# A change to a kernel

A Trainium2 kernel in raw Bass. Each change is traced through the code before it is run; then its result is given, and at the end why.

## The inputs

From the reference program:

~~~python
kernel_name = 'mk_conv_seq_d2_conv_nchw64_d1e6c0'
~~~

The reference program's inputs, by name, type and shape:

~~~text
x: float32 [16, 64, 128, 128]
L0_conv_lpf: float32 [7]
L1_conv_fg_w1: float32 [16, 64]
L1_conv_fg_w2: float32 [64, 16]
L1_conv_q_w: float32 [64, 64]
L1_conv_q_b: float32 [64]
L1_conv_sr1_w: float32 [64, 64, 8, 8]
L1_conv_sr1_b: float32 [64]
L1_conv_ln1_g: float32 [64]
L1_conv_ln1_b: float32 [64]
L1_conv_kv1_w: float32 [64, 128]
L1_conv_kv1_b: float32 [128]
L1_conv_sr2_w: float32 [64, 64, 16, 16]
L1_conv_sr2_b: float32 [64]
L1_conv_ln2_g: float32 [64]
L1_conv_ln2_b: float32 [64]
L1_conv_kv2_w: float32 [64, 128]
L1_conv_kv2_b: float32 [128]
L1_conv_dw_w: float32 [64, 1, 3, 3]
L1_conv_proj_w: float32 [64, 64]
L1_conv_proj_b: float32 [64]
~~~

## The kernel

This version passes the check below. Parts that the changes do not touch are left out, as marked.

~~~python
from contextlib import ExitStack
import numpy as np
import concourse.bass as bass
from concourse import mybir
F32 = mybir.dt.float32
BF16 = mybir.dt.bfloat16
ALU = mybir.AluOpType
ACT = mybir.ActivationFunctionType
AX = mybir.AxisListType
B, C, S = 16, 64, 128
NPIX = S * S
HALF = NPIX // 2
RANK = NPIX // 2
KH = 65
CK = 87
STEPS = 26
WAITS = 4
ORDER = [*range(33, 65), *range(33), *range(65, 128)]
AHEAD = 2
NP = 4
CUTS = [HALF * i // NP for i in range(NP + 1)]
MIDS = [a + int(0.44 * (b - a)) for a, b in zip(CUTS, CUTS[1:])]
SIGNED = sum(b - m for m, b in zip(MIDS, CUTS[1:]))
REMW = np.array([61, 62, 63, 64, 65, 66, 125, 126, 127])
REMY = np.array([128, 129, 130, 131, 132, 256, 257, 258, 259, 260])
BIG = 1.0e30
SMALL = {}
_off = 0
for _n, _w in (("ident", 128), ("pair", 128), ("ones64", 64), ("cdft", 128), ("sdft", 128), ("nsdft", 128),
               ("fdft", 128), ("edft", 128), ("swap", 128), ("phalf", 128),
               ("ut", 261), ("dt", 384), ("d0", 64), ("d1", 64), ("ur", 80), ("w1", 32), ("w2", 128), ("qw", 128), ("qb", 1),
               ("sr1b", 1), ("sr2b", 1), ("ln1g", 1), ("ln1b", 1), ("ln2g", 1), ("ln2b", 1),
               ("kv1w", 128), ("kv2w", 128), ("k1b", 1), ("v1b", 1), ("k2b", 1), ("v2b", 1),
               ("dw", 9), ("pw", 128)):
    SMALL[_n] = (_off, _w)
    _off += _w
NSMALL = _off
class Queue:
    def __init__(self, sem):
        self.sem, self.count, self.ops, self.seen = sem, 0, [], {}
    def wait(self, *tokens):
        for t in tokens:
            if t is not None and self.seen.get(t[0], 0) < t[1]:
                self.seen[t[0]] = t[1]
                self.ops.append(lambda e, t=t: e.wait_ge(t[0], t[1]))
    def do(self, fn, *tokens, inc=True):
        self.wait(*tokens)
        if not inc:
            self.ops.append(fn)
            return None
        self.count += 1
        self.ops.append(lambda e: fn(e).then_inc(self.sem, 1))
        return (self.sem, self.count)
    def dma(self, sem, n, out, in_, *tokens):
        self.wait(*tokens)
        self.ops.append(lambda e: e.dma_start(out, in_).then_inc(sem, 16))
        return (sem, 16 * n)
    def run(self, e):
        for op in self.ops:
            op(e)
def program(nc, xa, xb, lev, msel, xh, small, sr1w, sr2w, restw, out, nb=B):
    ctx = ExitStack()
    with ctx:
        def sb(name, shape, dt=F32):
            return ctx.enter_context(nc.sbuf_tensor(name, shape, dt))
        def sem(name):
            return ctx.enter_context(nc.semaphore(name))
        cst = sb("cst", [128, NSMALL])
        R5 = sb("R5", [128, 2048])
        R6 = sb("R6", [128, 8192])
        R1 = sb("R1", [128, 10240])
        R2 = sb("R2", [128, 8448])
        Z = sb("Z", [128, C, S])
        R4 = sb("R4", [128, 8448])
        W = sb("Wk", [128, 3072])
# ... lines 76 to 80 left out
        KST = sb("KST", [104, 4, 320], BF16)
        identb = sb("identb", [128, 128], BF16)
        ps = ctx.enter_context(nc.psum_tensor("ps", [128, 8, 512], F32))
        def c(name, rows=128):
            o, w = SMALL[name]
            return cst[0:rows, o:o + w]
# ... lines 87 to 91 left out
        XH = [(R4, R2)[k // 4][:, o:o + 1024].rearrange("p (c w) -> p c w", c=8)
              for k, o in enumerate([0, 1024, 2048, 3072, 4352, 5376, 6400, 7424])]
        RE = R1[:, 0:C * KH].rearrange("p (c k) -> p c k", c=C)
        IM = R1[:, C * KH:2 * C * KH].rearrange("p (c k) -> p c k", c=C)
        MAG = R4[:, 0:66 * C].rearrange("p (k c) -> p k c", c=C)
        GATE = R4[:, 66 * C:132 * C].rearrange("p (k c) -> p k c", c=C)
        MAGT = R2[:, 0:33 * 128]
        HID = R2[0:32, 33 * 128:66 * 128]
        XF = R2[:, 0:S * C].rearrange("p (w c) -> p w c", c=C)
        XFT = R4[:, 0:64 * S].rearrange("p (v h) -> p v h", h=S)
        PB = R1[:, :].rearrange("p (b k n) -> p b k n", b=2, k=10)
        T1 = [W[:, 261 * i:261 * i + 261] for i in range(2)]
        Y = [W[:, 522 + 522 * i:1044 + 522 * i].rearrange("p (j n) -> p j n", j=2) for i in range(2)]
        VT = [W[:, 1566 + 261 * i:1827 + 261 * i] for i in range(2)]
        YR = [W[0:80, 2088 + 261 * i:2349 + 261 * i] for i in range(2)]
        T1R = W[0:72, 2610:2871]
        dr = R4[0:80, 7296:8320].rearrange("p (k n) -> p k n", k=8)
        XR = [W[:, 2872 + 72 * i:2944 + 72 * i].rearrange("p (g w) -> p g w", g=8) for i in range(2)]
        V = [R4[0:CK, 4224 + 1536 * i:5760 + 1536 * i].rearrange("p (i g n) -> p i g n", i=3, g=4) for i in range(2)]
        S1 = [W[:, 512 * i:512 * i + 512].rearrange("p (g k) -> p g k", g=4) for i in range(2)]
        SQR = [W[:, 1024 + 260 * i:1284 + 260 * i].rearrange("p (g k) -> p g k", g=4) for i in range(2)]
        SQI = [W[:, 1544 + 260 * i:1804 + 260 * i].rearrange("p (g k) -> p g k", g=4) for i in range(2)]
        A1 = [W[:, 512 * i:512 * i + 512].rearrange("p (g k) -> p g k", g=4) for i in range(2)]
        A2 = [W[:, 1024 + 512 * i:1536 + 512 * i].rearrange("p (g k) -> p g k", g=4) for i in range(2)]
        RR = [W[:, 2048 + 512 * i:2560 + 512 * i] for i in range(2)]
        XS, XQ, XN, KK = (R2[0:64, 320 * i:320 * i + 320] for i in range(4))
        VS = R2[0:64, 1280:1664]
        KS = R2[0:64, 1664:2144].bitcast(BF16).rearrange("p (l k) -> p l k", l=3)
        VX = R2[:, 2944:3328].rearrange("p (b k) -> p b k", b=12)
        XP = R2[:, 2944:3264]
        VP1 = R2[0:64, 2144:2468].rearrange("p (a b) -> p a b", a=18)
        VP2 = R2[0:64, 2468:2568].rearrange("p (a b) -> p a b", a=10)
        QL = R2[:, 3328:4352].bitcast(BF16)
        TAP1 = R1[:, 0:2048].rearrange("p (t o) -> p t o", o=64)
        TAP2 = R1[:, 2048:10240].rearrange("p (t o) -> p t o", o=64)
        QH = R5[:, 0:1024].bitcast(BF16)
        QM = R5[:, 1024:2048].bitcast(BF16)
        QS = [R6[0:104, 4096 * i:4096 * i + 4096].bitcast(BF16)
              .rearrange("p (h n) -> p h n", h=4) for i in range(2)]
        QS.append(R2[0:104, 4352:8448].bitcast(BF16).rearrange("p (h n) -> p h n", h=4))
        MX = [R2[:, 2576 + 16 * i:2592 + 16 * i].rearrange("p (a b) -> p a b", a=4) for i in range(2)]
        M8 = [R2[:, 2608 + 16 * i:2624 + 16 * i].bitcast(BF16).rearrange("p (a b c) -> p a b c", a=4, c=2)
              for i in range(2)]
        RD = [R2[:, 2640 + 16 * i:2656 + 16 * i].rearrange("p (a b) -> p a b", a=4) for i in range(2)]
        RX = [R2[:, 512 * i:512 * i + 512] for i in range(2)]
        MR = [W[0:8, 2560 + 256 * i:2816 + 256 * i].bitcast(BF16) for i in range(2)]
        OR = [W[:, 512 * i:512 * i + 512] for i in range(2)]
        ON = W[:, 1024:1536]
        RS = [W[:, 1536 + 512 * i:2048 + 512 * i] for i in range(2)]
# ... lines 141 to 147 left out
        sems = [sem("s_pe"), sem("s_act"), sem("s_dve"), sem("s_pool")]
        def queues():
            return [Queue(x) for x in sems] + [Queue(None)]
        def load_next(sp, it, half, *after):
            src = (xa, xb)[half][bass.ds(it, 1), :, :, :].rearrange("a c t n -> (a t) c n")
            for t in range(2):
                tok = sp.dma(s_xc[half], t + 1, xc[64 * t:64 * t + 64, 4096 * half:4096 * half + 4096], src[t, :, :], *after)
            return tok
        def load_image(sp, it, k, *after):
            xr = xh[bass.ds(it, 1), :, :].rearrange("a h n -> (a h) n")
            return sp.dma(s_xh[k], 1, XH[k].rearrange("p c w -> p (c w)"), xr[:, 1024 * k:1024 * k + 1024], *after)
        def add_median(pool, k, *after):
            return pool.do(lambda e: e.tensor_tensor(
                XH[k], XH[k], sB[:, 8 * k:8 * k + 8].unsqueeze(2).to_broadcast([128, 8, 128]), ALU.add), *after)
        def load_rest(sp, *after):
            return sp.dma(s_dr, 1, R4[0:80, 7296:8320], restw, *after)
        def median(pe, act, dve, pool, t_xc, bank, bk, after):
# ... lines 165 to 185 left out
            for k in range(STEPS):
                mid = mids[:, k % 2:k % 2 + 1]
                b = dve.do(lambda e, k=k, mid=mid: e.tensor_tensor(mid, lo, hs[:, k + 1:k + 2], ALU.add), a, a2, up)
                for i in range(NP):
                    o0, o1, o2 = CUTS[i], MIDS[i], CUTS[i + 1]
                    a = dve.do(lambda e, i=i, o0=o0, o1=o1, mid=mid: e.tensor_scalar(
                        junk[:, 0:o1 - o0], xc[:, o0:o1], mid, None, ALU.is_le, ALU.add, accum_out=cnt[:, i:i + 1]),
                        b, *t_xc, after, free, a)
                    s_ = act.do(lambda e, i=i, o1=o1, o2=o2, mid=mid: e.activation(
                        junka[:, 0:o2 - o1], xc[:, o1:o2], ACT.Sign, bias=mid, scale=-1.0,
                        accum_out=cnt[:, NP + i:NP + i + 1]), b, *t_xc, after, free, s_)
                    if i == 0 and up is not None:
                        up = dve.do(lambda e: e.tensor_tensor(hi, hi, lift, ALU.min), up)
                    yield
                pe.do(lambda e: e.matmul(P0(NP), lhsT=c("pair"), rhs=cnt[:, 0:NP], start=True, stop=False),
                      a, s_, bk[0], inc=False)
                free = p = pe.do(lambda e: e.matmul(P0(NP), lhsT=c("phalf"), rhs=cnt[:, NP:2 * NP], start=False, stop=True))
                a = bk[0] = dve.do(lambda e: e.tensor_reduce(g, P0(NP), axis=AX.X, op=ALU.add), p)
# ... lines 204 to 225 left out
            a = dve.do(lambda e: e.tensor_reduce(pm[:, 0:1], mm, axis=AX.X, op=ALU.min), a)
            sw = pe.do(lambda e: e.transpose(ps[0:1, bank, 384:512], pm[:, 0:1], c("ident")), a, bk[0])
            a = bk[0] = dve.do(lambda e: e.tensor_copy(row[:, :], ps[0:1, bank, 384:512]), sw)
            a = dve.do(lambda e: e.tensor_tensor(row[:, 0:64], row[:, 0:64], row[:, 64:128], ALU.min), a)
# ... lines 230 to 237 left out
            a = dve.do(lambda e: e.tensor_scalar(q, q, -1.0, 0.0, ALU.mult, ALU.max), a)
            a = dve.do(lambda e: e.tensor_scalar(dg, c("ident", 64)[:, 0:64], q, None, ALU.mult), a)
            yield
            p = pe.do(lambda e: e.matmul(ps[:, bank, 448:512], lhsT=ones[:, :], rhs=dg, start=True, stop=True), a, bk[0])
            bk[0] = dve.do(lambda e: e.tensor_copy(sB[:, :], ps[:, bank, 448:512]), p)
            done.append(bk[0])
        done = []
        def loop(it):
# ... lines 246 to 248 left out
            BA, BC, BT = [0], [3, 4], [5]
            fA, fC, fT, fB, fD = [None] * len(BA), [None] * len(BC), [None] * len(BT), None, None
            bk7 = [None]
            tX, tA, tB, tC, tV, tZ, tR = {}, {}, {}, {}, {}, {}, {}
            freeT, freeY, freeV, freeVT, freeYR = [None] * 2, [None] * 2, [None] * 2, [None] * 2, [None] * 2
            done.clear()
            med = median(pe, act, dve, pool, t_xc, 7, bk7, None)
            def slot(n=1):
                for _ in range(n if open_[0] else 0):
                    next(med, None)
            def rest_in(r):
                k = r % 2
                for w0, w1, o in ((61, 67, 0), (125, 128, 6)):
                    tX[r] = pool.do(lambda e, w0=w0, w1=w1, o=o: e.tensor_copy(
                        XR[k][:, :, o:o + w1 - w0], XH[r][:, :, w0:w1]), tR.get(r - 2))
            def rest_up(r):
                p = pe.do(lambda e: e.matmul(ps[0:72, 7, 0:261], lhsT=XR[r % 2].rearrange("p g w -> p (g w)"), rhs=ut,
                                             start=True, stop=True), tX[r], bk7[0])
                bk7[0] = tR[r] = dve.do(lambda e: e.tensor_copy(T1R, ps[0:72, 7, 0:261]), p, tR.get(r - 1))
            def rest_up2(r):
                p = pe.do(lambda e: e.matmul(ps[0:80, 7, 0:261], lhsT=c("ur", 72), rhs=T1R, start=True, stop=True),
                          tR[r], bk7[0])
                bk7[0] = tR[r] = act.do(lambda e: e.activation(YR[r % 2], ps[0:80, 7, 0:261], ACT.Relu, scale=4.0),
                                        p, freeYR[r % 2])
            open_ = [False]
            for n in range(C + 6):
                open_[0] = n >= WAITS
                if n % 8 == 0 and n < C:
                    rest_in(n // 8)
                if n < C:
# ... lines 279 to 284 left out
                if 0 <= m < C:
                    k, vb, x = m % 2, (m // 4) % 2, m % len(BT)
                    for i in range(3):
                        p = pe.do(lambda e, i=i, k=k, x=x: e.transpose(ps[0:CK, BT[x], 128 * i:128 * i + 128],
                                                                       VT[k][:, CK * i:CK * i + CK], c("ident")),
                                  tC[m], fT[x], inc=i == 2)
                    freeVT[k] = p
                    tV[m] = fT[x] = dve.do(lambda e, m=m, vb=vb, x=x: e.tensor_copy(
                        V[vb][:, :, m % 4, :], ps[0:CK, BT[x], 0:384].rearrange("p (i n) -> p i n", i=3)), p, freeV[vb])
                m = n - 1
                if 0 <= m < C:
# ... lines 296 to 298 left out
                    for j in range(2):
                        p = pe.do(lambda e, j=j, k=k: e.matmul(ps[:, 1 + j, 0:261], lhsT=ut[:, 128 * j:128 * j + 128],
                                                               rhs=T1[k], start=True, stop=True), tA[m], fB, inc=j == 1)
                    freeT[k] = p
                    tB[m] = fB = act.do(lambda e, k=k: e.activation(Y[k], ps[:, 1:3, 0:261], ACT.Relu, scale=4.0),
# ... lines 304 to 307 left out
                m = n - 5
                if 0 <= m < C and m % 4 == 3:
                    gq, vb = m // 4, (m // 4) % 2
                    for i in range(3):
                        p = pe.do(lambda e, i=i, vb=vb: e.matmul(ps[:, 6, :], lhsT=dt[:, i, :], rhs=V[vb][:, i, :, :],
                                                                 start=i == 0, stop=i == 2), tV[m], fD, inc=i == 2)
                    freeV[vb] = p
                    tZ[gq] = fD = dve.do(lambda e, gq=gq: e.tensor_copy(
                        Z[:, 4 * gq:4 * gq + 4, :], ps[:, 6, :].rearrange("p (g w) -> p g w", g=4)), p, (s_out, 16))
                m = n - 2
                if 0 <= m < C:
                    k, r, x = m % 2, m // 8, m % len(BC)
                    for j in range(2):
                        o = slice(64 * j, 64 * j + 64)
                        pe.do(lambda e, k=k, j=j, o=o, x=x: e.matmul(ps[o, BC[x], 0:261], lhsT=c(f"d{j}"), rhs=Y[k][:, j, :],
                                                                start=True, stop=False), tB[m], tR[r], fC[x], inc=False)
                    for j in range(2):
                        o = slice(64 * j, 64 * j + 64)
                        p = pe.do(lambda e, k=k, m=m, r=r, o=o, x=x: e.matmul(ps[o, BC[x], 0:261], lhsT=dr[:, m % 8, o], rhs=YR[r % 2],
                                                                         start=False, stop=True), inc=j == 1)
                    freeY[k] = p
                    if m % 8 == 7:
                        freeYR[r % 2] = p
                    tC[m] = fC[x] = dve.do(lambda e, k=k, x=x: e.tensor_copy(VT[k], ps[:, BC[x], 0:261]), p, freeVT[k])
                slot(1 if n % 3 else 0)
            last_of = {1: fB, 2: fB, 6: fD, **dict(zip(BA, fA)), **dict(zip(BC, fC)), **dict(zip(BT, fT))}
            f1, fr, fi = ([last_of[b], last_of[b + 1]] for b in (0, 2, 4))
            lD = last_of[6]
# ... lines 336 to 338 left out
            for n in range(17):
                slot(1)
                if n < 16:
                    k = n % 2
                    for i in range(4):
                        p = pe.do(lambda e, n=n, i=i, k=k: e.matmul(
                            ps[:, k, 128 * i:128 * i + 128], lhsT=Z[:, 4 * n + i, :], rhs=c("fdft"),
                            start=True, stop=True), tZ[n], f1[k], inc=i == 3)
                    tS[n] = f1[k] = dve.do(lambda e, k=k: e.tensor_copy(
                        S1[k], ps[:, k, :].rearrange("p (g k) -> p g k", g=4)), p, freeS[k], freeT[0], freeT[1], freeY[0], freeY[1], freeVT[0], freeVT[1])
                m = n - 1
                if m >= 0:
# ... lines 351 to 353 left out
                    pe.do(lambda e, k=k, pr=pr: e.matmul(pr, lhsT=c("cdft"), rhs=S1[k][:, :, 0:65],
                                                         start=True, stop=False), tS[m], fr[k], fi[k], inc=False)
                    p1 = pe.do(lambda e, k=k, pr=pr: e.matmul(pr[:, :, 1:64], lhsT=c("sdft"), rhs=S1[k][:, :, 65:128],
                                                              start=False, stop=True))
                    pe.do(lambda e, k=k, pi=pi: e.matmul(pi, lhsT=c("nsdft"), rhs=S1[k][:, :, 0:65],
                                                         start=True, stop=False), inc=False)
                    p2 = pe.do(lambda e, k=k, pi=pi: e.matmul(pi[:, :, 1:64], lhsT=c("cdft"), rhs=S1[k][:, :, 65:128],
                                                              start=False, stop=True))
# ... lines 362 to 375 left out
            for grp in range(9):
                k = grp % 2
                np_ = 4 if grp < 8 else 1
                for i in range(np_):
                    p = pe.do(lambda e, grp=grp, i=i, k=k: e.transpose(
                        ps[:, 5 + k, 128 * i:128 * i + 128],
                        MAG[:, 2 * (4 * grp + i):2 * (4 * grp + i) + 2, :].rearrange("p k c -> p (k c)"),
                        c("ident")), tq, mz, bk[k], inc=i == np_ - 1)
                bk[k] = dve.do(lambda e, grp=grp, np_=np_, k=k: e.tensor_copy(
                    MAGT[:, 512 * grp:512 * grp + 128 * np_], ps[:, 5 + k, 0:128 * np_]), p, freeT[0], freeT[1], tX[7])
                tT.append(bk[k])
            lT = bk
            bk = [f1[0], f1[1]]
            tH = []
            for grp in range(9):
# ... lines 391 to 394 left out
                bk[k] = act.do(lambda e, grp=grp, k=k, w=w: e.activation(HID[:, 512 * grp:512 * grp + w],
                                                                         ps[0:32, k, 0:w], ACT.Gelu), p)
                tH.append(bk[k])
                slot(1)
            lH = bk
            bk = [fr[0], fr[1]]
            tG = None
            for grp in range(9):
                k, np_ = grp % 2, 4 if grp < 8 else 1
                for i in range(np_):
                    pp = 4 * grp + i
                    p = pe.do(lambda e, pp=pp, i=i, k=k: e.matmul(
                        ps[:, 2 + k, 128 * i:128 * i + 128], lhsT=HID[:, 128 * pp:128 * pp + 128], rhs=c("w2", 32),
                        start=True, stop=True), tH[grp], bk[k], inc=i == np_ - 1)
                tG = bk[k] = act.do(lambda e, grp=grp, np_=np_, k=k: e.activation(
                    GATE[:, 8 * grp:8 * grp + 2 * np_, :].rearrange("p k c -> p (k c)"),
# ... lines 411 to 418 left out
            for n in range(18):
# ... lines 420 to 425 left out
                    a3 = pool.do(lambda e, k=k, s4=s4: e.tensor_tensor(A1[k][:, :, 65:128], IM[:, s4, 1:64],
                                                                       gt[:, s4, 1:64], ALU.mult), tG, freeA[k], tI[n])
                    a4 = pool.do(lambda e, k=k, s4=s4: e.tensor_tensor(A2[k][:, :, 65:128], RE[:, s4, 1:64],
                                                                       gt[:, s4, 1:64], ALU.mult), tR[n])
                    tP[n] = (a1, a2, a3, a4)
                    if n == 7:
                        t_w1 = sp.dma(s_w1, 1, TAP1[:, :, :], sr1w, *tP[7])
                        t_w2[1] = sp.dma(s_w2[1], 1, TAP2[:, 33:65, :], sr2w[:, 33:65, :])
                m = n - 1
                if 0 <= m < 16:
                    k = m % 2
                    for i in range(4):
                        o = ps[:, k, 128 * i:128 * i + 128]
                        pe.do(lambda e, o=o, i=i, k=k: e.matmul(o, lhsT=A1[k][:, i, :], rhs=c("cdft"),
                                                                start=True, stop=False), *tP[m], bI[k], inc=False)
                        p = pe.do(lambda e, o=o, i=i, k=k: e.matmul(o, lhsT=A2[k][:, i, :], rhs=c("sdft"),
                                                                    start=False, stop=True), inc=i == 3)
                    freeA[k] = p
                    tRR[m] = bI[k] = act.do(lambda e, k=k: e.activation(RR[k], ps[:, k, :], ACT.Copy), p, freeR[k])
                m = n - 2
                if 0 <= m:
                    k = m % 2
                    p = pe.do(lambda e, k=k: e.matmul(ps[:, 2 + k, :], lhsT=c("edft"), rhs=RR[k],
                                                      start=True, stop=True), tRR[m], bJ[k])
                    freeR[k] = p
                    slot(1)
                    tX[m] = bJ[k] = dve.do(lambda e, m=m, k=k: e.tensor_tensor(
                        XF[:, :, 4 * m:4 * m + 4].rearrange("p w g -> p g w"),
                        ps[:, 2 + k, :].rearrange("p (g w) -> p g w", g=4), Z[:, 4 * m:4 * m + 4, :], ALU.add), p)
            lJ, lI = bJ, bI
            t_w2[0] = sp.dma(s_w2[0], 1, TAP2[:, 0:33, :], sr2w[:, 0:33, :], *tP[15])
            t_w2[2] = sp.dma(s_w2[2], 1, TAP2[:, 65:128, :], sr2w[:, 65:128, :])
            for _ in med:
                pass
            bk = [lT[0], lT[0], lT[1], done[0]]
            tF = []
            for grp in range(16):
                k = grp % 4
                for i in range(4):
                    v = 4 * grp + i
                    p = pe.do(lambda e, v=v, i=i, k=k: e.transpose(
                        ps[:, 4 + k, 128 * i:128 * i + 128], XF[:, 2 * v:2 * v + 2, :].rearrange("p w c -> p (w c)"),
                        c("ident")), tX[15], bk[k], inc=i == 3)
                o = XFT[:, 4 * grp:4 * grp + 4, :]
                src = ps[:, 4 + k, :].rearrange("p (v h) -> p v h", h=S)
                if k % 2:
                    bk[k] = act.do(lambda e, o=o, src=src: e.activation(o, src, ACT.Copy), p, a2, a4, tX[15])
                else:
                    bk[k] = dve.do(lambda e, o=o, src=src: e.tensor_copy(o, src), p, a2, a4, tX[15])
            lF = bk[2:4]
            NU = 8
            b6, b7 = lF[0], lF[1]
            tL, tN, tE, tQm, tU, tMD, tR1, tM8 = {}, {}, {}, {}, {}, {}, {}, {}
            freeU, freeP, freeOR, freeRS, freeMX, freeM8, freeON, freeRD = {}, [None] * 2, [None] * 2, [None] * 2, \
                [None] * 2, [None] * 2, None, [None] * 2
            oo, _ = SMALL["qw"]
            def stage(g, j):
                nonlocal b6
                v0, o = 16 * g + 4 * j, 512 * j
                p = pe.do(lambda e: e.matmul(ps[:, 6, :], lhsT=c("qw"), rhs=XFT[:, v0:v0 + 4, :], start=True, stop=True),
                          b6, lF[0], lF[1])
                gone = [tL[u][0] for u in (2 * g - 2, 2 * g - 1) if u >= 0]
                a = act.do(lambda e: e.activation(QH[:, o:o + 512], ps[:, 6, :], ACT.Identity, bias=c("qb")),
                           p, p1, *gone)
                r = RS[j % 2]
                a = b6 = dve.do(lambda e: e.scalar_tensor_tensor(r, ps[:, 6, :], c("qb"), QH[:, o:o + 512],
                                                                 ALU.add, ALU.subtract), a, freeRS[j % 2])
                a = pool.do(lambda e: e.tensor_copy(QM[:, o:o + 512], r), a, *gone)
                freeRS[j % 2] = pool.do(lambda e: e.tensor_tensor(QL[:, o:o + 512], r, QM[:, o:o + 512], ALU.subtract), a)
                tQm[g] = freeRS[j % 2]
            def load_unit(u, a=0, b=24):
                g, par, k = u // 2, u % 2, u % 3
                for n in range(a, b):
                    r, h = n // 4, n % 4
                    r0 = 64 * par + 16 * h
                    t_ = sp.dma(s_qs[k], 24 * (u // 3) + n + 1, QS[k][16 * r:16 * r + 16, h, :],
                                (QH, QH, QH, QM, QM, QL)[r][r0:r0 + 16, :], tQm[g], freeU.get(u - 3))
                tL[u] = (t_,)
            def maxima(u, s4, i):
                t = 4 * u + s4
                k, h0, blk_, bq = t % 2, 2 * (i % 2), i // 2, i % 2
                for r in range(2):
                    q = QS[u % 3][0:96, h0 + r, 512 * s4 + 128 * blk_:512 * s4 + 128 * blk_ + 128]
                    p = pe.do(lambda e, q=q, r=r: e.matmul(ps[:, 2 + 2 * bq + r, 0:320], lhsT=q, rhs=KST[0:96, h0 + r, :],
                                                           start=True, stop=True),
                              tL[u][0], tK, bM[bq], inc=r == 1)
                bM[bq] = dve.do(lambda e: e.tensor_reduce(MX[k][:, blk_, h0:h0 + 2],
                                                          ps[:, 2 + 2 * bq:4 + 2 * bq, 0:320], axis=AX.X, op=ALU.max), p)
            def split_max(u, s4):
                t = 4 * u + s4
                k = t % 2
                a = dve.do(lambda e: e.tensor_copy(M8[k][:, :, :, 0], MX[k]), *bM, freeM8[k])
                tM8[t] = dve.do(lambda e: e.tensor_tensor(M8[k][:, :, :, 1], MX[k], M8[k][:, :, :, 0], ALU.subtract), a)
            def lay_max(u, s4):
                nonlocal b6
                t = 4 * u + s4
                k, a = t % 2, tM8[t]
                pb = ps[:, 6, 0:256].bitcast(BF16)
                for i in range(4):
                    p = pe.do(lambda e, i=i: e.transpose(pb[0:8, 128 * i:128 * i + 128],
                                                         M8[k][:, i, :, :].rearrange("p a b -> p (a b)"), identb[:, :]),
                              a, b6, inc=i == 3)
                freeM8[k] = p
                a = b6 = act.do(lambda e: e.activation(MR[k], pb[0:8, :], ACT.Copy), p, tN.get(t - 2))
                n = 4 * (t // 2)
                for h in range(4):
                    n += 1
                    tN[t] = sp.dma(s_m[k], n, QS[u % 3][96:104, h, 512 * s4:512 * s4 + 512], MR[k], a, freeU.get(u - 3))
            def scores(t, w):
                u, s4, k, g2 = t // 4, t % 4, t % 2, w % 2
                if w < 8:
                    h, c0 = w // 2, 128 * (w % 2)
                    p = pe.do(lambda e: e.matmul(ps[:, g2, :], lhsT=KST[:, h, c0:c0 + 128],
                                                 rhs=QS[u % 3][:, h, 512 * s4:512 * s4 + 512], start=True, stop=True),
                              tN[t], tL[u][0], bS[g2])
                else:
                    for r in range(2):
                        h = 2 * (w - 8) + r
                        p = pe.do(lambda e, h=h, r=r: e.matmul(
                            ps[64 * r:64 * r + 64, g2, :], lhsT=KST[:, h, 256:320],
                            rhs=QS[u % 3][:, h, 512 * s4:512 * s4 + 512], start=True, stop=True), bS[g2], inc=r == 1)
                if w == 9:
                    freeU[u] = p
                tE[t] = bS[g2] = act.do(lambda e: e.activation(PB[:, k, w, :], ps[:, g2, :], ACT.Exp),
                                        p, freeP[k])
            def weigh(t, i):
                nonlocal b7
                k = t % 2
                for h in range(4):
                    src = 2 * h + i if i < 2 else 8 + h // 2
                    p = pe.do(lambda e, h=h, src=src: e.matmul(
                        ps[32 * h:32 * h + 32, 7, :], lhsT=VX[:, 4 * i + h, :], rhs=PB[:, k, src, :],
                        start=i == 0, stop=i == 2), tE[t], b7, tV, inc=i == 2 and h == 3)
                if i == 2:
                    freeP[k] = p
                    tU[t] = b7 = act.do(lambda e: e.activation(OR[k], ps[:, 7, :], ACT.Copy), p, freeOR[k])
            def denominators(t):
                nonlocal b6
                k = t % 2
                for i in range(4):
                    p = pe.do(lambda e, i=i: e.transpose(ps[:, 6, 128 * i:128 * i + 128], OR[k][:, 128 * i:128 * i + 128],
                                                         c("ident")), tU[t], b6, inc=i == 3)
                b6 = dve.do(lambda e: e.reciprocal(
                    RD[k], ps[:, 6, :].rearrange("p (a h d) -> p a h d", a=4, h=4)[:, :, :, 16]), p, tR1.get(t - 2))
                tR1[t] = pool.do(lambda e: e.tensor_copy(
                    RX[k].rearrange("p (a h d) -> p a h d", a=4, h=4), RD[k].unsqueeze(3).to_broadcast([128, 4, 4, 32])),
                    b6, freeRD[k], tK)
            def normalise(t):
                nonlocal b6
                k = t % 2
                for i in range(4):
                    p = pe.do(lambda e, i=i: e.transpose(ps[:, 6, 128 * i:128 * i + 128], RX[k][:, 128 * i:128 * i + 128],
                                                         c("ident")), tR1[t], b6, inc=i == 3)
                freeRD[k] = p
                freeOR[k] = tMD[t] = b6 = dve.do(lambda e: e.tensor_tensor(ON, OR[k], ps[:, 6, :], ALU.mult), p, freeON)
            def project_out(t):
                nonlocal b6, freeON
                u, s4 = t // 4, t % 4
                w0 = 2 * (16 * (u // 2) + 4 * s4) + u % 2
                for i in range(4):
                    p = pe.do(lambda e, i=i: e.matmul(ps[:, 6, 128 * i:128 * i + 128], lhsT=ON[:, 128 * i:128 * i + 128],
                                                      rhs=c("pw"), start=True, stop=True), tMD[t], b6, inc=i == 3)
                freeON = p
                zz = Z[:, :, w0:w0 + 7:2].rearrange("p c w -> p w c")
                b6 = dve.do(lambda e: e.tensor_tensor(
                    zz, ps[:, 6, :].rearrange("p (w c) -> p w c", w=4)[:, :, 0:64], zz, ALU.add), p)
                return b6
            def conv1():
                for n in range(32):
                    i, j, r = n // 4, n % 4, 64 * (n % 2)
                    p = pe.do(lambda e, n=n, i=i, j=j, r=r: e.matmul(
                        ps[r:r + 64, 0, 0:256].rearrange("p (a b) -> p a b", a=16), lhsT=TAP1[:, n, :],
                        rhs=XFT[:, j::4, i::8], start=n < 2, stop=n >= 30), *lF, lI[0], t_w1, inc=n == 31)
                return p
            def conv2(part):
                for x in range(32 * part, 32 * part + 32):
                    n = ORDER[x]
                    i, j, r = n // 8, n % 8, 64 * (x % 2)
                    p = pe.do(lambda e, n=n, i=i, j=j, r=r, x=x: e.matmul(
                        ps[r:r + 64, 1, 0:64].rearrange("p (a b) -> p a b", a=8), lhsT=TAP2[:, n, :],
                        rhs=XFT[:, j::8, i::16], start=x < 2, stop=x >= 126), lI[1],
                        t_w2[0 if n < 33 else 1 if n < 65 else 2], inc=x == 127)
                return p
            stage(0, 0)
# ... lines 610 to 632 left out
                b = dve.do(lambda e, s0=s0, s1=s1, n=n: e.tensor_scalar(
                    XN[:, s0:s1], XN[:, s0:s1], c(f"ln{n}g", 64), c(f"ln{n}b", 64), ALU.mult, ALU.add), a)
            tap = {}
            for i, (s0, s1, n, vp, w) in enumerate(segs):
                o, _ = SMALL[f"kv{n}w"]
                p = pe.do(lambda e, s0=s0, s1=s1, o=o, i=i: e.matmul(ps[0:64, 4 * i, s0:s1], lhsT=cst[0:64, o:o + 64],
                                                                rhs=XN[:, s0:s1], start=True, stop=True), b)
                a = dve.do(lambda e, s0=s0, s1=s1, n=n, i=i: e.tensor_scalar(
                    KK[:, s0:s1], ps[0:64, 4 * i, s0:s1], c(f"k{n}b", 64), 0.25, ALU.add, ALU.mult), p)
            for i, (s0, s1, n, vp, w) in enumerate(segs):
                o, _ = SMALL[f"kv{n}w"]
                p = pe.do(lambda e, s0=s0, s1=s1, o=o, i=i: e.matmul(ps[0:64, 4 * i + 1, s0:s1], lhsT=cst[0:64, o + 64:o + 128],
                                                                rhs=XN[:, s0:s1], start=True, stop=True), b)
                tap[i] = act.do(lambda e, s0=s0, s1=s1, n=n, vp=vp, w=w, i=i: e.activation(
                    vp[:, 1:w + 1, 1:w + 1], ps[0:64, 4 * i + 1, s0:s1].rearrange("p (a b) -> p a b", a=w),
                    ACT.Identity, bias=c(f"v{n}b", 64)), p, vz)
            a = dve.do(lambda e: e.tensor_copy(KS[:, 0, :], KK), a)
            a1 = dve.do(lambda e: e.tensor_tensor(XQ, KK, KS[:, 0, :], ALU.subtract), a)
            a = dve.do(lambda e: e.tensor_copy(KS[:, 1, :], XQ), a1)
            a = dve.do(lambda e: e.tensor_tensor(KS[:, 2, :], XQ, KS[:, 1, :], ALU.subtract), a)
            fK = [a, a]
            for h in range(4):
                for l in range(3):
                    p = pe.do(lambda e, h=h, l=l: e.matmul(ps[0:96, h % 2, 0:320], lhsT=selk[:, l, h, :],
                                                           rhs=KS[:, l, :], start=l == 0, stop=l == 2),
                              a, tap[1], fK[h % 2], inc=l == 2)
                tK = fK[h % 2] = act.do(lambda e, h=h: e.activation(KST[0:96, h, :], ps[0:96, h % 2, 0:320], ACT.Copy), p)
            for i, (s0, s1, n, vp, w) in enumerate(segs):
                dst = VS[:, 0:256] if n == "1" else VS[:, 256:320]
                dst = dst.rearrange("p (a b) -> p a b", a=w)
                o9, _ = SMALL["dw"]
                av, before = tap[i], [tap[1], tap[1]]
                for t9 in range(9):
                    dx, dy = t9 // 3, t9 % 3
                    sc = cst[0:64, o9 + 3 * dy + dx:o9 + 3 * dy + dx + 1]
                    win = vp[:, dx:dx + w, dy:dy + w]
                    part = (XS, XN)[t9 % 2][:, 0:w * w].rearrange("p (a b) -> p a b", a=w) if t9 else dst
                    m = pool.do(lambda e, part=part, win=win, sc=sc: e.tensor_scalar(part, win, sc, None, ALU.mult),
                                before[t9 % 2], av if t9 == 0 else None)
                    if t9:
                        m = before[t9 % 2] = pool.do(lambda e, dst=dst, part=part: e.tensor_tensor(dst, dst, part, ALU.add),
                                                     m, av)
                    av = m
            av = pool.do(lambda e: e.tensor_copy(VS[:, 320:384], VS[:, 256:320]), av)
            pe.wait(tK, (dve.sem, dve.count))
            bS, bM = [None, None], [None, None]
            for s4 in range(AHEAD):
                for i in range(8):
                    maxima(0, s4, i)
                split_max(0, s4)
                lay_max(0, s4)
            for i in range(3):
                p = pe.do(lambda e, i=i: e.transpose(ps[:, 7, 64 * i:64 * i + 64], VS[:, 128 * i:128 * i + 128],
                                                     c("ident", 64)[:, 0:64]), av, b7, inc=i == 2)
            a0 = [dve.do(lambda e: e.memset(VX[:, 0:8, 16:32], 1.0)), dve.do(lambda e: e.memset(VX[:, 8:12, :], 0.0)),
                  dve.do(lambda e: e.memset(VX[:, 0:8, 0:16], 0.0))]
            for r in range(2):
                a0.append(dve.do(lambda e, r=r: e.memset(VX[64 * r:64 * r + 64, 8 + r:12:2, 16:32], 1.0), *a0))
            for i in range(2):
                dve.do(lambda e, i=i: e.tensor_copy(
                    VX[:, 4 * i:4 * i + 4, 0:16], ps[:, 7, 64 * i:64 * i + 64].rearrange("p (h d) -> p h d", h=4)), p, *a0)
            for r in range(2):
                tV = dve.do(lambda e, r=r: e.tensor_copy(
                    VX[64 * r:64 * r + 64, 8 + r:12:2, 0:16],
                    ps[64 * r:64 * r + 64, 7, 128:192].rearrange("p (h d) -> p h d", h=4)[:, r::2, :]))
            b7 = tV
            load_unit(1)
            last, late, tH = None, None, {}
            NT = 4 * NU
            for t in range(NT + 2):
                u, s4 = t // 4, t % 4
                nu, ns = (t + AHEAD) // 4, (t + AHEAD) % 4
                live, prev, done2 = t < NT, 0 <= t - 1 < NT, t >= 2
                todo = [lambda i=i: maxima(nu, ns, i) for i in range(8)] if nu < NU and live else []
                stages = u // 2 + 1 if live and u % 2 == 0 and s4 in (1, 2) and u // 2 + 1 < 4 else 0
                def some():
                    if todo:
                        todo.pop(0)()
                for w in range(10):
                    if live:
                        scores(t, w)
                    if w == 0 and late:
                        split_max(*late)
                    if w < 8:
                        some()
                    if w == 1 and prev:
                        weigh(t - 1, 0)
                    if w == 1 and late:
                        lay_max(*late)
                    if w == 2 and done2:
                        normalise(t - 2)
                    if w == 3 and prev:
                        weigh(t - 1, 1)
                    if w == 4 and done2:
                        last = project_out(t - 2)
                    if w == 6 and prev:
                        weigh(t - 1, 2)
                    if w in (5, 7) and stages:
                        stage(stages, 2 * s4 - 2 + (w - 5) // 2)
                    if w == 9 and prev:
                        denominators(t - 1)
                    if w == 9 and live and u == 6:
                        for k in (2 * s4, 2 * s4 + 1):
                            tH[k] = load_image(sp, it, k, tQm[3], freeU[5])
                        if s4 == 3:
                            t_dr = load_rest(sp)
                    if w == 9 and live and u == 7:
                        if s4 == 0:
                            t_a = load_next(sp, it, 0, freeU[6])
                        for k in (2 * s4, 2 * s4 + 1):
                            add_median(pool, k, tH[k], done[0])
                    if w == 9 and live:
                        if u % 2 == 0 and s4 == 3 and u + 2 < NU:
                            load_unit(u + 2, 0, 12)
                        if u % 2 and s4 == 0 and u + 1 < NU:
                            load_unit(u + 1, 12, 24)
                        if u % 2 and s4 and u + 2 < NU:
                            load_unit(u + 2, 8 * s4 - 8, 8 * s4)
                late = (nu, ns) if nu < NU and live else None
            sp.wait(t_dr, t_a, last)
            sp.ops.append(lambda e: e.sem_clear(s_out))
            sp.ops.append(lambda e: e.dma_start(ob.rearrange("a h n -> (a h) n"),
                                                Z[:, :, :].rearrange("p c w -> p (c w)")).then_inc(s_out, 16))
        def finish():
            with nc.Block() as blk:
                blk.sync(lambda e: sp.run(e))
                blk.gpsimd(lambda e: pool.run(e))
                blk.scalar(lambda e: act.run(e))
                blk.vector(lambda e: dve.run(e))
                blk.tensor(lambda e: pe.run(e))
        def clear(*more):
            for q in sems + s_xh + s_qs + s_m + s_w2 + s_xc + [s_w1, s_dr, *more]:
                nc.sync.sem_clear(q)
            nc.all_engine_barrier()
        pe, act, dve, pool, sp = queues()
        t_c = sp.dma(s_c, 1, cst[:, :], small)
        t_l = sp.dma(s_w1, 1, R2[0:64, 0:1152], lev)
        t_l2 = sp.dma(s_w2[0], 1, R2[96:104, 2000:3280], msel)
        t_xc = [load_next(sp, B - 2, 0), load_next(sp, B - 1, 1)]
        t_xh = [load_image(sp, B - 1, k) for k in range(8)]
        t_r = load_rest(sp)
        dve.do(lambda e: e.tensor_copy(selk[:, :, :, :].rearrange("p a b c -> p (a b c)"), R2[0:64, 0:1152]), t_l)
        dve.do(lambda e: e.tensor_copy(KST[96:104, :, :].rearrange("p a b -> p (a b)"), R2[96:104, 2000:3280]), t_l2)
        dve.do(lambda e: e.tensor_copy(identb[:, :], c("ident")), t_c)
        o1 = dve.do(lambda e: e.memset(ones[:, :], 1.0))
        dve.ops.append(lambda e: e.memset(st[:, 60:61], 0.0).then_inc(s_out, 16))
        pe.wait(t_c, o1)
        done.clear()
        for _ in median(pe, act, dve, pool, t_xc, 7, [None], None):
            pass
        for k in range(8):
            add_median(pool, k, t_xh[k], done[0], t_r)
        again = Queue(None)
        sp.wait(done[0])
        sp.ops.append(lambda e: e.sem_clear(s_xc[0]))
        load_next(again, B - 1, 0)
        again.wait((s_xc[0], 32))
        sp.ops.append(again.run)
        finish()
        clear(s_c)
# ... lines 793 to 798 left out
def host_layout(inp):
    g = {k[8:] if k.startswith("L") else k: np.asarray(v) for k, v in inp.items()}
    sm = np.zeros((128, NSMALL), np.float32)
    def put(name, a, r0=0):
        o, w = SMALL[name]
        sm[r0:r0 + a.shape[0], o:o + a.shape[1]] = a
    n = np.arange(128)
    ang = 2 * np.pi * np.outer(n, n) / 128
    r = 1 / np.sqrt(128.0)
    put("ident", np.eye(128))
    put("pair", (n[:, None] % 64 == n[None, :] % 64) * 1.0)
    put("ones64", np.full((64, 64), 1 / 64))
# ... lines 811 to 850 left out
    put("qb", np.tile(g["q_b"], 2).reshape(128, 1))
# ... lines 852 to 859 left out
    def taps(w, k):
        return np.ascontiguousarray(w.reshape(64, 64, k, k // 2, 2).transpose(4, 1, 2, 3, 0).reshape(128, k * k // 2, 64))
# ... lines 862 to 873 left out
def kernel(**inputs):
    import concourse.bacc as _bacc
    from concourse.bass_utils import run_bass_kernel_spmd as _run
    nc = _bacc.Bacc("TRN2", target_bir_lowering=False, num_devices=1)
    arrays = host_layout(inputs)
    args = [nc.dram_tensor(k, a.shape, F32, kind="ExternalInput").ap() for k, a in arrays.items()]
    args.append(nc.dram_tensor("out_dram", (B, S, C * S), F32, kind="ExternalOutput").ap())
    program(nc, *args)
    r = _run(nc, [arrays], core_ids=[0])
    return np.ascontiguousarray(r.results[0]["out_dram"].reshape(B, S, C, S).transpose(0, 2, 1, 3))
~~~

## The check

Each version is built for the chip and then run in the instruction-level simulator with its race detector on. The run must end, and the outputs must be finite and agree with the reference within bounds. A version can fail by a data race, a semaphore race, a deadlock, NaN or inf, wrong values, a read of memory that it has not written, or a refusal by the build. The simulator fills memory that was never written with NaN and refuses most reads of bytes that still belong to an earlier tile.

## Change 1, to the kernel above

~~~diff
--- before.py
+++ after.py
@@ -14,12 +14,12 @@
 KH = 65
 CK = 87
 STEPS = 26
-WAITS = 4
+WAITS = 6
 ORDER = [*range(33, 65), *range(33), *range(65, 128)]
 AHEAD = 2
 NP = 4
 CUTS = [HALF * i // NP for i in range(NP + 1)]
-MIDS = [a + int(0.44 * (b - a)) for a, b in zip(CUTS, CUTS[1:])]
+MIDS = [a + int(0.46 * (b - a)) for a, b in zip(CUTS, CUTS[1:])]
 SIGNED = sum(b - m for m, b in zip(MIDS, CUTS[1:]))
 REMW = np.array([61, 62, 63, 64, 65, 66, 125, 126, 127])
 REMY = np.array([128, 129, 130, 131, 132, 256, 257, 258, 259, 260])
@@ -474,6 +474,7 @@
                     bk[k] = dve.do(lambda e, o=o, src=src: e.tensor_copy(o, src), p, a2, a4, tX[15])
             lF = bk[2:4]
             NU = 8
+            tV = None
             b6, b7 = lF[0], lF[1]
             tL, tN, tE, tQm, tU, tMD, tR1, tM8 = {}, {}, {}, {}, {}, {}, {}, {}
             freeU, freeP, freeOR, freeRS, freeMX, freeM8, freeON, freeRD = {}, [None] * 2, [None] * 2, [None] * 2, \
@@ -511,6 +512,23 @@
                               tL[u][0], tK, bM[bq], inc=r == 1)
                 bM[bq] = dve.do(lambda e: e.tensor_reduce(MX[k][:, blk_, h0:h0 + 2],
                                                           ps[:, 2 + 2 * bq:4 + 2 * bq, 0:320], axis=AX.X, op=ALU.max), p)
+            def values():
+                nonlocal b7, tV
+                for i in range(3):
+                    p = pe.do(lambda e, i=i: e.transpose(ps[:, 7, 64 * i:64 * i + 64], VS[:, 128 * i:128 * i + 128],
+                                                         c("ident", 64)[:, 0:64]), av, b7, inc=i == 2)
+                a0 = [dve.do(lambda e: e.memset(VX[:, 0:8, 16:32], 1.0)), dve.do(lambda e: e.memset(VX[:, 8:12, :], 0.0)),
+                      dve.do(lambda e: e.memset(VX[:, 0:8, 0:16], 0.0))]
+                for r in range(2):
+                    a0.append(dve.do(lambda e, r=r: e.memset(VX[64 * r:64 * r + 64, 8 + r:12:2, 16:32], 1.0), *a0))
+                for i in range(2):
+                    dve.do(lambda e, i=i: e.tensor_copy(
+                        VX[:, 4 * i:4 * i + 4, 0:16], ps[:, 7, 64 * i:64 * i + 64].rearrange("p (h d) -> p h d", h=4)), p, *a0)
+                for r in range(2):
+                    tV = dve.do(lambda e, r=r: e.tensor_copy(
+                        VX[64 * r:64 * r + 64, 8 + r:12:2, 0:16],
+                        ps[64 * r:64 * r + 64, 7, 128:192].rearrange("p (h d) -> p h d", h=4)[:, r::2, :]))
+                b7 = tV
             def split_max(u, s4):
                 t = 4 * u + s4
                 k = t % 2
@@ -681,21 +699,6 @@
                     maxima(0, s4, i)
                 split_max(0, s4)
                 lay_max(0, s4)
-            for i in range(3):
-                p = pe.do(lambda e, i=i: e.transpose(ps[:, 7, 64 * i:64 * i + 64], VS[:, 128 * i:128 * i + 128],
-                                                     c("ident", 64)[:, 0:64]), av, b7, inc=i == 2)
-            a0 = [dve.do(lambda e: e.memset(VX[:, 0:8, 16:32], 1.0)), dve.do(lambda e: e.memset(VX[:, 8:12, :], 0.0)),
-                  dve.do(lambda e: e.memset(VX[:, 0:8, 0:16], 0.0))]
-            for r in range(2):
-                a0.append(dve.do(lambda e, r=r: e.memset(VX[64 * r:64 * r + 64, 8 + r:12:2, 16:32], 1.0), *a0))
-            for i in range(2):
-                dve.do(lambda e, i=i: e.tensor_copy(
-                    VX[:, 4 * i:4 * i + 4, 0:16], ps[:, 7, 64 * i:64 * i + 64].rearrange("p (h d) -> p h d", h=4)), p, *a0)
-            for r in range(2):
-                tV = dve.do(lambda e, r=r: e.tensor_copy(
-                    VX[64 * r:64 * r + 64, 8 + r:12:2, 0:16],
-                    ps[64 * r:64 * r + 64, 7, 128:192].rearrange("p (h d) -> p h d", h=4)[:, r::2, :]))
-            b7 = tV
             load_unit(1)
             last, late, tH = None, None, {}
             NT = 4 * NU
@@ -711,6 +714,8 @@
                 for w in range(10):
                     if live:
                         scores(t, w)
+                    if t == 0 and w == 8:
+                        values()
                     if w == 0 and late:
                         split_max(*late)
                     if w < 8:
@@ -719,14 +724,16 @@
                         weigh(t - 1, 0)
                     if w == 1 and late:
                         lay_max(*late)
-                    if w == 2 and done2:
-                        normalise(t - 2)
                     if w == 3 and prev:
                         weigh(t - 1, 1)
-                    if w == 4 and done2:
+                    if w == 3 and done2:
+                        normalise(t - 2)
+                    if w == 5 and done2:
                         last = project_out(t - 2)
                     if w == 6 and prev:
                         weigh(t - 1, 2)
+                    if w == 9 and prev:
+                        denominators(t - 1)
                     if w in (5, 7) and stages:
                         stage(stages, 2 * s4 - 2 + (w - 5) // 2)
                     if w == 9 and prev:
~~~

### Trace

**Step 1, hunks in order.**
- `WAITS` goes from 4 to 6. The median generator's slots open at `n >= 6` in the conv loop.
- `MIDS` fraction goes from 0.44 to 0.46. This moves the DVE/ACT split of `xc` per cut, and with it the widths of `junk` and `junka`, and `SIGNED`.
- `tV = None` is added after `NU = 8`.
- `values()` is new: transposes of `VS` into bank 7, then memsets and copies into `VX`, under `nonlocal b7, tV`.
- The inline block with the same work is removed before `load_unit(1)`.
- `values()` is called at `t == 0 and w == 8`.
- `normalise(t - 2)` moves from w=2 to w=3, after `weigh(t - 1, 1)`. `project_out` moves from w=4 to w=5.
- `if w == 9 and prev: denominators(t - 1)` is added ahead of the stage lines. The last context line is another `if w == 9 and prev:`.

**Step 2, the constants.** HALF is 8192 and each cut holds 2048 columns. int(0.46*2048) = 942 for DVE (901 before) and 1106 for ACT (1147 before). `SIGNED` becomes 4*1106 = 4424, and it is computed from MIDS, so any formula built on it follows. Does `junk[:, 0:942]` fit? The definitions of `junk` and `junka` are in left-out lines, so that stays unseen. WAITS only delays when `slot` draws from `med`. The remainder is still drained by `for _ in med: pass` before `done[0]` is read in `bk = [lT[0], lT[0], lT[1], done[0]]`. The bank 7 users in the conv loop pass `bk7[0]` back and forth in queueing order, whichever slots are open.

**Step 3, the name tV.** Earlier in `loop`, `tV` is the conv stage's dict. Tokens such as `tV[m]` are evaluated when `do` is called, so rebinding to None after `XFT` is built loses nothing. `values` and `weigh` are nested in `loop`, and `nonlocal` finds both names. `av` is bound by the depthwise block before `values` runs. Does any `weigh` run before `tV` is set? At t=0, `prev` is `0 <= -1`, false. The first `weigh(0, 0)` is at t=1, w=1, after `values()` at t=0, w=8. It waits for the final tV, which is last in the DVE sequence.

**Step 4, the moved block's memory and waits.** The transposes wait for `av` (the last Pool write of VS) and `b7 = lF[1]`, the last reader of bank 7. Between the old and new places, does anything overwrite VS, R2 columns 1280:1664 on 64 partitions? `RX` covers 0:1024, MX/M8/RD cover 2576:2672, and QS[2] starts at 4352. `load_image` into R2 comes only at u=6. VX is 2944:3328, and none of these meet it. QL is 3328:4352, adjacent and not overlapping.

Does `scores` or `maxima` at t=0 lean on the waits that moved? `scores(0, w)` uses banks 0 and 1, whose earlier readers are covered by `pe.wait(tK, (dve.sem, dve.count))`, which remains. Its data waits are `tN[t]` and `tL[u][0]`. The first RX write, which overlaps XS and XN, is reached through `tU[0]`, which waits for `tV`, so it is still after `av`. The move closes.

**Step 5, the bank 6 order.** For a middle trip, t=9 (u=2, s4=1): lay_max at w=1, normalise(7) at w=3, project_out(7) at w=5, stage at w=5 and w=7, then the w=9 calls. Each call gives PE the current `b6` and leaves its last reader in `b6`. In `stage`, the DVE read waits for the ACT read, so the one token covers both. `project_out` waits for `tMD[t]`, set at w=3, and sets `freeON` for the next `normalise`. The last trip, t=33, has `done2` true and `prev` false (32 < 32 fails). It runs normalise(31) at w=3 and project_out(31) at w=5. `last` is then set for `sp.wait(t_dr, t_a, last)`. The reorder holds.

**Step 6, how many times does denominators run?** The diff adds a guarded call and keeps the old guard after the stage lines. The old guard's body, `denominators(t - 1)`, is not removed. At w == 9 both guards are true whenever `prev` is, and the stage guard between them needs w in (5, 7). Two calls with the same argument are therefore queued back to back, on trips t=1 to t=32.

**Step 7, the first pair by hand: t=1, w=9, `denominators(0)`, k=0.**
First call:
- PE makes four transposes of OR[0] into bank 6, after `tU[0]` and `b6`.
- DVE `e.reciprocal(RD[k], ...)` writes R2[:, 2640:2656], waiting for `p, tR1.get(t - 2)`, which is tR1.get(-2) = None. Call its token D1; b6 = D1.
- Pool `e.tensor_copy(RX[k]..., RD[k].unsqueeze(3)...)` reads RD[0] after D1. Call its token G1; tR1[0] = G1.

Second call:
- PE makes four transposes again, waiting for `tU[0]` and `b6` = D1. No Pool token appears.
- DVE writes RD[0] again, waiting for the new `p` and `tR1.get(-2)` = None.
- Pool copies again after the second reciprocal, overwriting tR1[0].

Is the second DVE write of RD[0] ordered after the Pool read behind G1? G1 is waited for by nobody: tR1[0] is replaced before `normalise(0)` uses it. The second reciprocal depends on PE, which depends on D1 alone. G1 also depends on D1, so the two are siblings. The DVE queue's instructions between the pair are none. DVE and Pool are independent processors, per the Trainium skill's overview page, and synchronise only through semaphores.

**Step 8, could an indirect order exist on later trips?** For t=2, `denominators(1)` uses k=1, and `tR1.get(-1)` is None again. From argument 2 on, the wait is for tR1[t-2], the previous user of that slot, not for the first copy of the same trip. Each pair repeats the gap. The PE transposes may in practice take longer than the small Pool copy, but elapsed time is no ordering.

**Step 9, the rest of the duplicate.** OR[k] is rewritten only after `freeOR[k]`, set by normalise later. The two RX writes are both Pool, each core on the same 16 partitions, so no cross-core read arises, but the second write waits for nothing that follows the first, so these two are unordered as well. Bank 6 is chained by b6. Both reciprocals produce the same numbers, so values would stay right. The first defect is the unordered read and write of RD.

**Step 10, weighing.** The first unordered pair is Pool reading RD[0] against DVE rewriting RD[0], at t=1, w=9. It is missing on every schedule and in every trip's duplicate, so a race detector should report it. The `junk` width is the only other open point, and it rests on unseen lines. No deadlock appears: every wait points to an increment queued earlier. The forecast is a data race on RD.

Verdict before the run: it fails with a data race (chance of passing: 4 in 100).

### Result

The version failed with a data race.

~~~text
RaceCondition: Single-core race (core 0)
WRITE(R2) without proper synchronization with prior op READ(R2) which is Pool instruction #209, but this WRITE is only synchronized with Pool instructions through #204.
Prior Instruction I-1971 :  PL TensorCopy wait:S[s_act]>=327 out=[dt.float32@R2_set:[[8448, 128], [1, 512]]] in=[dt.float32@R2_set+2640:[[8448, 128], [1, 16], [0, 32]]]  update:S[s_pool]++1
Current Instruction I-4990 : DVE Reciprocal wait:S[s_pe]>=520 out=[dt.float32@R2_set+2640:[[8448, 128], [1, 16]]] in=[dt.float32@ps_set+3088:[[4096, 128], [32, 16]]]  update:S[s_dve]++1
~~~

## Trying a fix

Steps 6 and 7 found this. The Pool TensorCopy, #209, reads RD[0] at R2+2640; the repeated `e.reciprocal` rewrites it, synchronized with Pool only through #204. The added guard duplicated `denominators(t - 1)`. One call must remain; dropping the old one keeps the change's placement.

~~~diff
--- before.py
+++ after.py
@@ -737,6 +737,4 @@
                     if w in (5, 7) and stages:
                         stage(stages, 2 * s4 - 2 + (w - 5) // 2)
-                    if w == 9 and prev:
-                        denominators(t - 1)
                     if w == 9 and live and u == 6:
                         for k in (2 * s4, 2 * s4 + 1):
~~~

With one call per trip, a slot of RD is rewritten only two trips later, and that reciprocal waits for `tR1.get(t - 2)`, the Pool copy that read it. The bank 6 chain through `b6` stays whole, and at w == 9 no `stage` call runs, so the kept position changes no order. The remaining risk is a hidden fault in the moved `values()` or in the new widths of `junk` and `junka`, whose definitions are left out. Chance of passing: 91 in 100.

The patched version passed the check.

The run confirms that a single `denominators(t - 1)` per trip clears the race; the patched version was not run on a chip. The patch cures the fault, because within one run of the `loop` body every reciprocal that rewrites RD[k] now waits, through `tR1.get(t - 2)`, for the Pool copy that last read it. It gives up only a repeat of the same computation. The other hunks passed together, and no run tested them singly.

## Why change 1 failed

The rule comes from the code and the message: a rewrite of RD[k] must be ordered, by a wait or a chain of waits, after its last Pool reader. Before the change, one call per argument made `tR1.get(t - 2)` that wait.

Both reciprocals have the same input, so a chip would likely store equal bits and only the checker objects (not run). The Trainium skill's overview calls unsynchronised access a hazard.

The trace in hindsight. The forecast was right, and for the real cause. Steps 6 and 7 decide the case, and step 7 names the exact pair of the message.

Step 4 is wrong in one detail: the first RX write is RX[0], columns 0:512 of R2, which overlaps XS (0:320) and XQ (320:640). XN (640:960) is overlapped by RX[1] alone. That write still comes after `av`, so the step's conclusion stands.

Step 2 left the width of `junk` open, on left-out lines. The patched version keeps 0.46 and passed, so that doubt is settled for the simulator. It also keeps `values()` and the later `normalise`, as steps 4 and 5 expected. No second fault showed.

To carry over. When a diff adds a call to a helper that queues instructions, check whether the old call remains. If it does, test whether the helper's reuse waits, here `tR1.get(t - 2)`, or another chain of waits cover a repeat with the same argument.
